# A change to a kernel

A Trainium2 kernel in Tile for eight cores. Each change is traced through the code before it is run; then its result is given, and at the end why.

## The inputs

From the reference program:

~~~python
kernel_name = 'mk_adj_resnorm_d2_adj_256_fabafa'
def setup_float32(seed: int = 0):
    np.random.seed(seed)
    _w = jnp.asarray
    def _rec_inputs():
        import jax
        import jax.numpy as jnp
        _gk = jax.random.key(0)
        x = -0.0002928 + 1 * jax.random.normal(jax.random.fold_in(_gk, 1), (16, 1024, 256), jnp.float32)
        _a = jax.random.bernoulli(jax.random.fold_in(_gk, 2), 0.03125, (1024, 1024))
        _a = jnp.logical_or(_a, jnp.swapaxes(_a, -1, -2))
        _a = jnp.logical_or(_a, jnp.eye(1024, dtype=bool))
        _af = _a.astype(jnp.float32)
        _af = _af * jax.random.uniform(jax.random.fold_in(_gk, 3), (1024, 1024), jnp.float32, 0.05, 5.06092)
        adj = _af
        return x, adj
    x, adj = _rec_inputs()
    def _L0_gnn_setup():
        import jax, jax.numpy as jnp
        import numpy as np
        HEADS = 4
        key = jax.random.key(0)
        k1, k2, k3 = jax.random.split(key, 3)
        B, N, C = (16, 1024, 256)
        x = jax.random.normal(k1, (B, N, C), dtype=jnp.float32)
        para = jnp.ones((1, C, 32, 32), dtype=jnp.float32)
        adj = jax.random.normal(k2, (N, N), dtype=jnp.float32)
        kv_w = jax.random.normal(k3, (C, 2 * C), dtype=jnp.float32) * 0.02
        return {'x': x, 'para': para, 'adj': adj, 'kv_w': kv_w}
    _L0_gnn_all = _L0_gnn_setup()
    _L0_gnn_in = {k: v for k, v in _L0_gnn_all.items() if k in ('para', 'kv_w', )}
    del _L0_gnn_all
    def _L1_gnn_setup():
        import jax, jax.numpy as jnp
        import numpy as np
        EPS = 1e-05
        def _batchnorm(x, gamma, beta):
            mu = jnp.mean(x, axis=0)
            var = jnp.var(x, axis=0)
            return (x - mu) * jax.lax.rsqrt(var + EPS) * gamma + beta
        key = jax.random.key(0)
        ks = jax.random.split(key, 4)
        b, n, d, h, o = (32, 2048, 256, 512, 256)
        features = jax.random.normal(ks[0], (b, n, d), dtype=jnp.float32)
        A = jax.random.uniform(ks[1], (n, n), dtype=jnp.float32)
        lim1 = float(np.sqrt(6.0 / (d + h)))
        W1 = jax.random.uniform(ks[2], (h, d), minval=-lim1, maxval=lim1, dtype=jnp.float32)
        b1 = jnp.zeros((h,), jnp.float32)
        lim2 = float(np.sqrt(6.0 / (h + o)))
        W2 = jax.random.uniform(ks[3], (o, h), minval=-lim2, maxval=lim2, dtype=jnp.float32)
        b2 = jnp.zeros((o,), jnp.float32)
        g1 = jnp.ones((h,), jnp.float32)
        be1 = jnp.zeros((h,), jnp.float32)
        g2 = jnp.ones((o,), jnp.float32)
        be2 = jnp.zeros((o,), jnp.float32)
        return {'features': features, 'A': A, 'W1': W1, 'b1': b1, 'g1': g1, 'be1': be1, 'W2': W2, 'b2': b2, 'g2': g2, 'be2': be2}
    _L1_gnn_all = _L1_gnn_setup()
    _L1_gnn_in = {k: v for k, v in _L1_gnn_all.items() if k in ('W1', 'b1', 'g1', 'be1', 'W2', 'b2', 'g2', 'be2', )}
    del _L1_gnn_all
    return {
        "x": x,
        "adj": adj,
        "L0_gnn_para": _L0_gnn_in["para"],
        "L0_gnn_kv_w": _L0_gnn_in["kv_w"],
        "L1_gnn_W1": _L1_gnn_in["W1"],
        "L1_gnn_b1": _L1_gnn_in["b1"],
        "L1_gnn_g1": _L1_gnn_in["g1"],
        "L1_gnn_be1": _L1_gnn_in["be1"],
        "L1_gnn_W2": _L1_gnn_in["W2"],
        "L1_gnn_b2": _L1_gnn_in["b2"],
        "L1_gnn_g2": _L1_gnn_in["g2"],
        "L1_gnn_be2": _L1_gnn_in["be2"],
    }
def setup_inputs():
    return {k: jnp.asarray(v).astype(jnp.bfloat16) for k, v in setup_float32(0).items()}
~~~

## The kernel

This version passes the check below. Parts that the changes do not touch are left out, as marked.

~~~python
from contextlib import ExitStack
import numpy as np
from concourse import dve_ops, mybir
from concourse.kernels.custom_comms.operand import DstId, remote_transfer
from concourse.libnrt import (
    TRN2_NUM_CORES_PER_NODE,
    PhysicalAddress,
    get_dma_mask_from_physical,
    logical_to_physical_core_id,
)
from concourse.masks import make_identity
NODE = TRN2_NUM_CORES_PER_NODE
BF = mybir.dt.bfloat16
F32 = mybir.dt.float32
ACT = mybir.ActivationFunctionType
ALU = mybir.AluOpType
AX = mybir.AxisListType
B = 2
N = 1024
C = 256
T = 8
H = 4
HD = 64
HID = 512
EPS = 1e-5
FMAX = 3.4028234e38
SM_SCALE = 1.0 * (1.0 + 1e-6) / (np.sqrt(HD) + 1e-6)
PIECES = (2, 2, 4, 4, 4)
WARM1 = 12
BUDGET = 520
FILL = 700
def input_shard_spec():
    return {"x": (("core_a", "core_b", "hbm"), None, None)}
def kernel(tc, ins, outs):
    nc = tc.nc
    out = outs[0]
    x_d, adj_d = ins["x"], ins["adj"]
    ET = mybir.EngineType
    with tc.sbuf_pool(name="keep", bufs=1) as keep, ExitStack() as pstack, ExitStack() as astack:
        psx = astack.enter_context(tc.psum_pool(name="psx", bufs=2))
        pso = astack.enter_context(tc.psum_pool(name="pso", bufs=1))
        psm = astack.enter_context(tc.psum_pool(name="psm", bufs=2))
        def misc(shape=(128, 512)):
            return psm.tile(list(shape), F32, name="misc")
        def xtile():
            return psx.tile([128, 2, 512], F32, name="X")
        def otile():
            return pso.tile([128, 2, 512], F32, name="O")
        ident = keep.tile([128, 128], BF, name="ident")
        make_identity(nc, ident[:])
        eps_t = keep.tile([128, 1], F32, name="eps_t")
        nc.vector.memset(eps_t[:], EPS)
        x1 = keep.tile([128, B, T, C], BF, name="x1")
        W1T = keep.tile([128, 2, HID], BF, name="W1T")
        W2T = keep.tile([128, 4, C], BF, name="W2T")
        g1 = keep.tile([128, 4], BF, name="g1")
        be1 = keep.tile([128, 4], BF, name="be1")
        g2 = keep.tile([128, 2], BF, name="g2")
        be2 = keep.tile([128, 2], BF, name="be2")
        hraw = keep.tile([128, 4, B, N], BF, name="hraw")
        st1 = keep.tile([128, 4, 2 * B, 6], F32, name="st1")
        with tc.sbuf_pool(name="early", bufs=1) as ep, tc.sbuf_pool(name="work", bufs=2) as wp:
            xs = ep.tile([128, B, T, C], BF, name="xs")
            xT = ep.tile([128, B, 2, N], BF, name="xT")
            adj = ep.tile([128, T, N], BF, name="adj")
            AT = ep.tile([128, T, N], BF, name="AT")
            para = ep.tile([128, 2, N], BF, name="para")
            kvw = ep.tile([128, 2, 2 * C], BF, name="kvw")
            kT = ep.tile([128, B, 2, N], BF, name="kT")
            qT = ep.tile([128, B, 2, N], BF, name="qT")
            va = ep.tile([128, B, T, H, HD + 1], BF, name="va")
            att = ep.tile([128, B, T, C], BF, name="att")
            fs = ep.tile([128, B, T, C], BF, name="fs")
            aggT = ep.tile([128, B, 2, N], BF, name="aggT")
            drow = ep.tile([128, N], F32, name="drow")
            rec = ep.tile([128, B, 4, 2, 2, 2], F32, name="rec")
# ... lines 77 to 97 left out
            invc = ep.tile([128, 128], BF, name="invc")
            nc.vector.memset(invc[:], 1.0 / C)
            onec = ep.tile([128, 1], BF, name="onec")
# ... lines 101 to 103 left out
            mhalf = ep.tile([128, T], F32, name="mhalf")
            nc.vector.memset(mhalf[:], -0.5)
            ones_f = ep.tile([128, 128], F32, name="ones_f")
            nc.gpsimd.memset(ones_f[:], 1.0)
            nc.gpsimd.memset(va[:, :, :, :, HD : HD + 1], 1.0)
            cn = ep.tile([128, B, T], F32, name="cn")
            ncn = ep.tile([128, B, T], F32, name="ncn")
            nc1 = ep.tile([128, T], F32, name="nc1")
            crow, chalf, W = {}, {}, {}
            def utile(t):
                return hraw[:, t % 4, :, :].rearrange("p b n -> p (b n)").bitcast(F32)
            def mm(out_ap, lhsT, rhs, start, stop):
                nc.tensor.matmul(out_ap, lhsT=lhsT, rhs=rhs, start=start, stop=stop)
            def rowmean(ps_ap, b, hf):
                for k in range(2):
                    mm(ps_ap, invc[:], xT[:, b, k, hf * 512 : (hf + 1) * 512], k == 0, k == 1)
            def colmean(pc, b, neg):
                for t in range(T):
                    for k in range(2):
                        mm(
                            pc[:, t : t + 1], xT[:, b, k, t * 128 : (t + 1) * 128], invc[:, 0:1],
                            t == 0 and k == 0, t == T - 1 and k == 1,
                        )
                nc.vector.tensor_copy(cn[:, b, :], pc[:, 0:T])
                nc.vector.tensor_scalar(out=ncn[:, b, :], in0=pc[:, 0:T], scalar1=neg, scalar2=None, op0=ALU.mult)
            def q_evac(b, ct, n0, n1, ps_ap):
                nc.vector.custom_op(
                    dve_ops.TENSOR_MUL_SAT, out=qT[:, b, ct, n0:n1], in0=ps_ap, in1=para[:, ct, n0:n1], s0=FMAX, s1=0.0
                )
            def kT_mm(ps_ap, b, hp, n0, n1):
                for k in range(2):
                    mm(ps_ap, kvw[:, k, hp * 128 : (hp + 1) * 128], xT[:, b, k, n0:n1], k == 0, k == 1)
            def v_piece(b, t2):
                ps = misc((128, 2, C))
                for i in range(2):
                    for k in range(2):
                        mm(
                            ps[:, i, :], xT[:, b, k, (2 * t2 + i) * 128 : (2 * t2 + i + 1) * 128],
                            kvw[:, k, C : 2 * C], i == 0 and k == 0, i == 1 and k == 1,
                        )
                evac(va[:, b, 2 * t2 : 2 * t2 + 2, :, 0:HD], ps[:].rearrange("p t (h d) -> p t h d", h=H))
                yield 526
            def kT_piece(b, hp, hf):
                ps = misc()
                kT_mm(ps[:], b, hp, hf * 512, hf * 512 + 512)
                evac(kT[:, b, hp, hf * 512 : hf * 512 + 512], ps[:])
                yield 526
            def u0_abs(t):
                u = utile(t)
                nc.scalar.activation(out=u, in_=crow[0][:], func=ACT.Abs, bias=ncn[:, 0, t : t + 1])
                return u, -1.0, 0.0
            def u0_min(t):
                u = utile(t)
                nc.vector.scalar_tensor_tensor(
                    out=u, in0=crow[0][:], scalar=cn[:, 0, t : t + 1], in1=chalf[0][:], op0=ALU.min, op1=ALU.subtract
                )
                return u, 2.0, ncn[:, 0, t : t + 1]
            def w0_sig(u, sc, bias):
                sg = wp.tile([128, N], BF, name="sg", bufs=4)
                nc.scalar.activation(out=sg[:], in_=u, func=ACT.Sigmoid, scale=sc, bias=bias)
                return sg
            def w0_mult(t, sg, eng):
                W[0, t] = wp.tile([128, N], BF, name="W", bufs=9)
                eng.tensor_tensor(out=W[0, t][:], in0=sg[:], in1=adj[:, t, :], op=ALU.mult)
            U1 = {}
            def u1_tile(t, how):
                u = utile(t)
                if how == "pool":
                    nc.gpsimd.tensor_scalar(
                        out=u, in0=crow[1][:], scalar1=cn[:, 1, t : t + 1], scalar2=2.0, op0=ALU.min, op1=ALU.mult
                    )
                    nc.gpsimd.tensor_tensor(out=u, in0=u, in1=crow[1][:], op=ALU.subtract)
                    U1[t] = (u, 0.5, ncn[:, 1, t : t + 1])
                else:
                    nc.scalar.activation(out=u, in_=crow[1][:], func=ACT.Abs, bias=nc1[:, t : t + 1])
                    U1[t] = (u, -0.5, 0.0)
            deg = ep.tile([128, T], F32, name="deg")
            dinv = ep.tile([128, T], F32, name="dinv")
            nd = fs[:, 1, 0:4, :].rearrange("p t (a c) -> p (t a) c", a=2)
            ddm = aggT[:, 1, :, :].rearrange("p d n -> p (d n)").bitcast(F32).rearrange("p (t c) -> p t c", t=T)
            noti = ep.tile([128, 128], BF, name="noti")
            nc.gpsimd.tensor_scalar(out=noti[:], in0=ident[:], scalar1=-1.0, scalar2=1.0, op0=ALU.mult, op1=ALU.add)
            def diag_blocks():
                for t in range(T):
                    blk = AT[:, t, t * 128 : (t + 1) * 128]
                    nc.gpsimd.tensor_tensor(out=nd[:, t, :], in0=blk, in1=noti[:], op=ALU.mult)
                for t in range(T):
                    blk = AT[:, t, t * 128 : (t + 1) * 128]
                    nc.gpsimd.tensor_tensor(out=blk, in0=blk, in1=ident[:], op=ALU.add)
            def degrees():
                pd = misc()
                for t in range(T):
                    for k in range(T):
                        mm(pd[:, t : t + 1], adj[:, k, t * 128 : (t + 1) * 128], onec[:], t == 0 and k == 0, False)
                    for k in range(T):
                        src = nd[:, t, :] if k == t else AT[:, k, t * 128 : (t + 1) * 128]
                        mm(pd[:, t : t + 1], src, onec[:], False, t == T - 1 and k == T - 1)
                    yield 460
                nc.vector.tensor_scalar(out=deg[:], in0=pd[:, 0:T], scalar1=1.0, scalar2=None, op0=ALU.add)
                nc.gpsimd.tensor_tensor(out=dinv[:], in0=deg[:], in1=mhalf[:], op=ALU.pow)
                yield 0
                for t in range(T):
                    nc.vector.tensor_scalar(
                        out=ddm[:, t, :], in0=ident[:], scalar1=dinv[:, t : t + 1], scalar2=None, op0=ALU.mult
                    )
            def drow_piece(hf):
                pr = misc()
                for i in range(4):
                    mm(pr[:, i * 128 : (i + 1) * 128], ones_f[:], ddm[:, 4 * hf + i, :], i == 0, i == 3)
                    if i % 2:
                        yield 500
                nc.vector.tensor_copy(drow[:, hf * 512 : (hf + 1) * 512], pr[:])
            def g1_piece(ct, hf):
                ps = misc()
                sl = slice(hf * 512, (hf + 1) * 512)
                for t in range(T):
                    mm(ps[:], xs[:, 1, t, ct * 128 : (ct + 1) * 128], W[1, t][:, sl], t == 0, t == T - 1)
                    if t % 2 == 1:
                        yield 526
                q_evac(1, ct, hf * 512, hf * 512 + 512, ps[:])
            def agg_mm(ps_ap, b, dt, nh, m0, m1):
                for mt in range(m0, m1):
                    mm(
                        ps_ap, fs[:, b, mt, dt * 128 : (dt + 1) * 128], AT[:, mt, nh * 512 : (nh + 1) * 512],
                        mt == 0, mt == T - 1,
                    )
            def agg_evac(b, dt, nh, ps_ap):
                sl = slice(nh * 512, (nh + 1) * 512)
                nc.vector.tensor_tensor(out=aggT[:, b, dt, sl], in0=ps_ap, in1=drow[:, sl], op=ALU.mult)
            def agg_piece(b, dt, nh):
                ps = misc()
                for m in range(0, T, 2):
                    agg_mm(ps[:], b, dt, nh, m, m + 2)
                    yield 526
                agg_evac(b, dt, nh, ps[:])
            def h_mm(ps_ap, b, ht, nh):
                for k in range(2):
                    mm(ps_ap, W1T[:, k, ht * 128 : (ht + 1) * 128], aggT[:, b, k, nh * 512 : (nh + 1) * 512], k == 0, k == 1)
            def h_piece(b, ht, nh):
                ps = misc()
                h_mm(ps[:], b, ht, nh)
                sl = slice(nh * 512, (nh + 1) * 512)
                evac(
                    hraw[:, ht, b, sl], ps[:],
                    (620, lambda: nc.vector.bn_stats(st1[:, ht, b * 2 + nh, :], hraw[:, ht, b, sl])),
                )
                yield 526
            def ln1_stats(b, nq):
                ts2 = slice(nq * 2, nq * 2 + 2)
                nc.vector.tensor_tensor(out=att[:, b, ts2, :], in0=att[:, b, ts2, :], in1=xs[:, b, ts2, :], op=ALU.add)
                s6 = wp.tile([128, 2, 6], F32, name="s6")
                mv = wp.tile([128, 2, 2], F32, name="mv")
                for i in range(2):
                    nc.vector.bn_stats(s6[:, i, :], att[:, b, nq * 2 + i, :])
                for i in range(2):
                    nc.vector.bn_aggr(mv[:, i, :], s6[:, i, :])
                return mv
            def ln1_apply(b, nq, dst, mv, sc, eng):
                for i in range(2):
                    t = nq * 2 + i
                    eng.tensor_scalar(
                        out=dst[:, b, t, :], in0=att[:, b, t, :], scalar1=mv[:, i, 0:1], scalar2=sc[:, i : i + 1],
                        op0=ALU.subtract, op1=ALU.mult,
                    )
            def ln1(b, nq):
                cell = {}
                def stats():
                    mv = cell["mv"] = ln1_stats(b, nq)
                    ve = wp.tile([128, 2], F32, name="ve")
                    nc.gpsimd.tensor_scalar(out=ve[:], in0=mv[:, :, 1], scalar1=EPS, scalar2=None, op0=ALU.add)
                    rs = cell["rs"] = wp.tile([128, 2], F32, name="rs")
                    nc.gpsimd.tensor_tensor(out=rs[:], in0=ve[:], in1=mhalf[:, 0:2], op=ALU.pow)
                    rd = cell["rd"] = wp.tile([128, 2], F32, name="rd")
                    nc.gpsimd.tensor_tensor(out=rd[:], in0=rs[:], in1=dinv[:, nq * 2 : nq * 2 + 2], op=ALU.mult)
                def apply():
                    ln1_apply(b, nq, fs, cell["mv"], cell["rd"], nc.vector)
                    ln1_apply(b, nq, x1, cell["mv"], cell["rs"], nc.gpsimd)
                return [(1250, stats), (0, None), (0, None), (520, apply)]
            def ln1_last(b, nq):
                mv = ln1_stats(b, nq)
                rs = wp.tile([128, 2], F32, name="rs")
                nc.scalar.activation(out=rs[:], in_=mv[:, :, 1], func=ACT.Sqrt, bias=eps_t[:, 0:1])
                nc.vector.reciprocal(rs[:], rs[:])
                rd = wp.tile([128, 2], F32, name="rd")
                nc.vector.tensor_tensor(out=rd[:], in0=rs[:], in1=dinv[:, nq * 2 : nq * 2 + 2], op=ALU.mult)
                ln1_apply(b, nq, fs, mv, rd, nc.vector)
                ln1_apply(b, nq, x1, mv, rs, nc.gpsimd)
            groups = [(b, 2 * h2 + i, hp) for b in range(B) for h2 in range(2) for hp in range(2) for i in range(2)]
            units = [g + (mp,) for g in groups for mp in range(4)]
            NU = len(units)
            Xs, Ps, Os = {}, {}, {}
            def S(u):
                b, nq, hp, mp = units[u]
                Xs[u] = xtile()
                for i in range(2):
                    mt = 2 * mp + i
                    for j in range(2):
                        pj = slice(j * 64, (j + 1) * 64)
                        mm(
                            Xs[u][:, j, i * 256 : (i + 1) * 256], kT[pj, b, hp, mt * 128 : (mt + 1) * 128],
                            qT[pj, b, hp, nq * 256 : (nq + 1) * 256], True, True,
                        )
            def EXP(u):
                Ps[u] = wp.tile([128, 2, 512], BF, name="P", bufs=6)
                nc.scalar.activation(
                    out=Ps[u][:], in_=Xs.pop(u)[:], func=ACT.Exp, scale=SM_SCALE * (2.0 if units[u][0] == 0 else 1.0)
                )
            def PV(u):
                b, nq, hp, mp = units[u]
                if (b, nq, hp, mp) == (0, 0, 0, 0) or (b == 1 and mp == 0):
                    Os[0] = otile()
                o, P = Os[0], Ps.pop(u)
                w_ = 4 * (HD + 1)
                r = rec[:, b, nq, hp, :, :]
                to = att[:, b, nq * 2 : nq * 2 + 2, hp * 128 : (hp + 1) * 128].rearrange("p t (j d) -> p j t d", j=2)
                if b == 0:
                    bank_ = (u // 4) % 2
                    for i in range(2):
                        for j in range(2):
                            for nt in range(2):
                                c0_ = (2 * j + nt) * (HD + 1)
                                mm(
                                    o[:, bank_, c0_ : c0_ + HD + 1], P[:, j, i * 256 + nt * 128 : i * 256 + (nt + 1) * 128],
                                    va[:, b, 2 * mp + i, 2 * hp + j, :],
                                    mp == 0 and i == 0 and j == 0 and nt == 0, mp == 3 and i == 1 and j == 1 and nt == 1,
                                )
                    sums = o[:, bank_, 0:w_].rearrange("p (j t d) -> p j t d", j=2, t=2)
                else:
                    for i in range(2):
                        for j in range(2):
                            for nt in range(2):
                                for half in range(2):
                                    pj = slice(half * 64, (half + 1) * 64)
                                    c0_ = (2 * j + nt) * (HD + 1)
                                    mm(
                                        o[:, half, c0_ : c0_ + HD + 1],
                                        P[pj, j, i * 256 + nt * 128 : i * 256 + (nt + 1) * 128],
                                        va[pj, b, 2 * mp + i, 2 * hp + j, :],
                                        mp == 0 and i == 0 and j == 0 and nt == 0,
                                        mp == 3 and i == 1 and j == 1 and nt == 1,
                                    )
                if mp == 3:
                    if b == 1:
                        ob = wp.tile([128, w_], F32, name="ob")
                        nc.vector.tensor_copy(ob[:], o[:, 1, 0:w_])
                        os_ = wp.tile([128, 2, 2, HD + 1], F32, name="os")
                        nc.vector.tensor_tensor(
                            out=os_[:].rearrange("p j t d -> p (j t d)"), in0=o[:, 0, 0:w_], in1=ob[:], op=ALU.add
                        )
                        sums = os_[:]
                    nc.vector.reciprocal(r, sums[:, :, :, HD])
                    nc.vector.tensor_tensor(
                        out=to, in0=sums[:, :, :, 0:HD], in1=r.unsqueeze(3).broadcast_to([128, 2, 2, HD]), op=ALU.mult
                    )
                    if hp == 1 and (b, nq) != (1, 3):
                        fill.extend(ln1(b, nq))
            ABS0, ORDER0 = (0, 3, 6), (0, 2, 1, 3, 5, 4, 6, 7)
            with tc.manual_schedule(engines={ET.PE, ET.Activation, ET.DVE}):
# ... lines 362 to 370 left out
                crow[0] = wp.tile([128, N], F32, name="crow", bufs=1)
                chalf[0] = wp.tile([128, N], F32, name="chalf", bufs=1)
# ... lines 373 to 380 left out
                nc.vector.tensor_copy(kT[:, 0, 0, :], k0[:].rearrange("p h n -> p (h n)"))
                nc.vector.tensor_scalar(out=chalf[0][:], in0=crow[0][:], scalar1=0.5, scalar2=None, op0=ALU.mult)
                u[1] = u0_min(1)
                sg[0] = w0_sig(*u[0])
                sg[1] = w0_sig(*u[1])
                u[2] = u0_min(2)
                w0_mult(0, sg[0], nc.vector)
                w0_mult(1, sg[1], nc.gpsimd)
                sg[2] = w0_sig(*u[2])
                u[3] = u0_abs(3)
                u[4] = u0_min(4)
                w0_mult(2, sg[2], nc.vector)
                sg[3] = w0_sig(*u[3])
                sg[4] = w0_sig(*u[4])
                u[5] = u0_min(5)
                w0_mult(3, sg[3], nc.vector)
                w0_mult(4, sg[4], nc.gpsimd)
                sg[5] = w0_sig(*u[5])
                u[6] = u0_abs(6)
                u[7] = u0_min(7)
                w0_mult(5, sg[5], nc.vector)
                sg[6] = w0_sig(*u[6])
                sg[7] = w0_sig(*u[7])
                w0_mult(6, sg[6], nc.vector)
                w0_mult(7, sg[7], nc.vector)
                ga = xtile()
                gb = [misc() for _ in range(2)]
                acc = [[ga[:, 0, :], ga[:, 1, :]], [gb[0][:], gb[1][:]]]
                for i, t in enumerate(ORDER0):
                    for ct in range(2):
                        for hf in range(2):
                            mm(
                                acc[ct][hf], xs[:, 0, t, ct * 128 : (ct + 1) * 128],
                                W[0, t][:, hf * 512 : (hf + 1) * 512], i == 0, i == T - 1,
                            )
                q_evac(0, 0, 0, 512, acc[0][0])
                q_evac(0, 0, 512, 1024, acc[0][1])
                S(0)
                S(1)
                q_evac(0, 1, 512, 1024, acc[1][1])
                evac_on_act = False
                def evac(out_ap, ps, then=None):
                    def on_act():
                        nc.scalar.copy(out=out_ap, in_=ps)
                        if then:
                            fill.append(then)
                    if evac_on_act and not act_jobs:
                        act_jobs.append(on_act)
                    else:
                        nc.vector.tensor_copy(out_ap, ps)
                        if then:
                            fill.append(then)
                def flush_act():
                    for j in act_jobs:
                        j()
                    act_jobs.clear()
                fill, act_jobs = [], []
                bg = []
                def mean1():
                    pc = misc()
                    colmean(pc, 1, -0.5)
                    nc.vector.tensor_scalar(out=nc1[:], in0=cn[:, 1, :], scalar1=-1.0, scalar2=None, op0=ALU.mult)
                    yield 400
                    crow[1] = wp.tile([128, N], F32, name="crow", bufs=1)
                    chalf[1] = wp.tile([128, N], F32, name="chalf", bufs=1)
                    for hf in range(2):
                        pc = misc()
                        sl = slice(hf * 512, hf * 512 + 512)
                        for k in range(2):
                            mm(pc[:], invc[:], xT[:, 1, k, sl], k == 0, k == 1)
                        nc.vector.tensor_copy(crow[1][:, sl], pc[:])
                        yield 526
                    nc.vector.tensor_scalar(out=chalf[1][:], in0=crow[1][:], scalar1=0.5, scalar2=None, op0=ALU.mult)
                for t2 in range(4):
                    bg.append((0, 2 * (t2 // 2), v_piece(0, t2)))
                bg.append((0, 2, mean1()))
                for hf in range(2):
                    bg.append((0, 4, kT_piece(0, 1, hf)))
                bg.append((4, 10, degrees()))
                for hf in range(2):
                    bg.append((0, 28, kT_piece(1, 0, hf)))
                for hf in range(2):
                    bg.append((14, 24, drow_piece(hf)))
                for t2 in range(4):
                    bg.append((10, 30, v_piece(1, t2)))
                for hf in range(2):
                    bg.append((24, 28 + 16 * hf, g1_piece(0, hf)))
                    if hf == 0:
                        for h2 in range(2):
                            bg.append((24, 36, kT_piece(1, 1, h2)))
                    bg.append((24, 36 + 16 * hf, g1_piece(1, hf)))
                for nh in range(2):
                    for dt in range(2):
                        bg.append((38, NU, agg_piece(0, dt, nh)))
                for nh in range(2):
                    for ht in range(4):
                        bg.append((38, NU, h_piece(0, ht, nh)))
                budget = 0.0
                def pull(u, add):
                    nonlocal budget
                    budget = min(budget + add, 1500)
                    while bg and (bg[0][1] <= u or (budget > 0 and bg[0][0] <= u)):
                        if bg[0][0] == 24 and len(w1_done) < T:
                            if bg[0][1] > u:
                                break
                            while len(w1_done) < T:
                                f = fill.pop(0)[1]
                                if f:
                                    f()
                        try:
                            budget -= next(bg[0][2])
                        except StopIteration:
                            bg.pop(0)
                fbudget = 0.0
                def refill(add):
                    nonlocal fbudget
                    fbudget = min(fbudget + add, 2000)
                    while fill and fbudget > 0:
                        cost, f = fill.pop(0)
                        if f is None:
                            break
                        f()
                        fbudget -= cost
                def u1_half(t, hf):
                    sl = slice(hf * 512, (hf + 1) * 512)
                    if hf == 0:
                        U1[t] = (utile(t), 1.0, ncn[:, 1, t : t + 1])
                    nc.vector.scalar_tensor_tensor(
                        out=U1[t][0][:, sl], in0=crow[1][:, sl], scalar=cn[:, 1, t : t + 1], in1=chalf[1][:, sl],
                        op0=ALU.min, op1=ALU.subtract,
                    )
                    if hf == 1:
                        u1_done.add(t)
                def tanh1(t):
                    uu, sc, bias = U1[t]
                    TH[t] = wp.tile([128, N], F32, name="th")
                    nc.scalar.activation(out=TH[t][:], in_=uu, func=ACT.Tanh, scale=sc, bias=bias)
                    fill[:0] = [(660, lambda hf=hf: w1_half(t, hf)) for hf in range(2)]
                def w1_half(t, hf):
                    sl = slice(hf * 512, (hf + 1) * 512)
                    if hf == 0:
                        W[1, t] = wp.tile([128, N], BF, name="W", bufs=9)
                    nc.vector.scalar_tensor_tensor(
                        out=W[1, t][:, sl], in0=TH[t][:, sl], scalar=1.0, in1=adj[:, t, sl], op0=ALU.add, op1=ALU.mult
                    )
                    if hf == 1:
                        w1_done.add(t)
                TH, w1_done, u1_done, u1_queued = {}, set(), set(), set()
                how1 = ("dve", "dve", "pool", "dve", "pool", "act", "pool", "dve")
                when1 = {6: 0, 8: 1, 10: 2, 14: 3, 16: 4, 18: 5, 22: 6, 24: 7}
                diag_blocks()
                for u in range(0, NU + 2, 2):
                    if u == 4:
                        u1_tile(2, "pool")
                    if u == 10:
                        u1_tile(4, "pool")
                    if u == 14:
                        u1_tile(6, "pool")
                    for t in [when1[v] for v in (u + 4, u + 5) if v in when1] if u >= 4 else [0]:
                        if u >= 4 and how1[t] == "dve" and t not in u1_queued:
                            u1_queued.add(t)
                            fill[:0] = [(660, lambda t=t, hf=hf: u1_half(t, hf)) for hf in range(2)]
                    if u == 4:
                        u1_queued.add(0)
                        fill[:0] = [(660, lambda hf=hf: u1_half(0, hf)) for hf in range(2)]
                    if u < NU:
                        EXP(u)
                    if u in when1:
                        t = when1[u]
                        if how1[t] == "act":
                            u1_tile(t, "act")
                        while not (how1[t] != "dve" or t in u1_done) or len(TH) - len(w1_done) > 1:
                            f = fill.pop(0)[1]
                            if f:
                                f()
                        tanh1(t)
                    flush_act()
                    if u + 2 < NU:
                        S(u + 2)
                    if u >= 2:
                        PV(u - 1)
                    evac_on_act = u >= 28
                    refill(2 * FILL)
                    pull(u, 2 * BUDGET)
                    if u < NU:
                        EXP(u + 1)
                    if u + 3 < NU:
                        S(u + 3)
                    if u < NU:
                        PV(u)
                    if u == 0:
                        q_evac(0, 1, 0, 512, acc[1][0])
                while bg or fill or act_jobs:
                    while bg:
                        for _ in bg[0][2]:
                            pass
                        bg.pop(0)
                    for j in act_jobs:
                        j()
                    act_jobs.clear()
                    while fill:
                        f = fill.pop(0)[1]
                        if f:
                            f()
                astack.close()
                ps8 = pstack.enter_context(tc.psum_pool(name="ps8", bufs=8))
                def bank(shape=(128, 512)):
                    return ps8.tile(list(shape), F32, name="bank")
                ag = {(dt, nh): bank() for nh in range(2) for dt in range(2)}
                for mt in range(6):
                    for nh in range(2):
                        for dt in range(2):
                            agg_mm(ag[dt, nh][:], 1, dt, nh, mt, mt + 1)
                ln1_last(1, 3)
                for nh in range(2):
                    for mt in range(6, T):
                        for dt in range(2):
                            agg_mm(ag[dt, nh][:], 1, dt, nh, mt, mt + 1)
                    for dt in range(2):
                        agg_evac(1, dt, nh, ag[dt, nh][:])
                for nh in range(2):
                    for ht in range(4):
                        ps = bank()
                        h_mm(ps[:], 1, ht, nh)
                        nc.vector.bn_stats(st1[:, ht, 2 + nh, :], ps[:])
                        nc.scalar.copy(out=hraw[:, ht, 1, nh * 512 : (nh + 1) * 512], in_=ps[:])
        def keep_warm(n, src):
            ps = bank()
            for i in range(n):
                nc.tensor.matmul(ps[:], lhsT=ident[:], rhs=src, start=i == 0, stop=i == n - 1)
        def exchange(st, nt, name):
            trip = keep.tile([128, nt, 3], F32, name=f"trip{name}")
            mv = keep.tile([128, nt, 2], F32, name=f"mv{name}")
            nc.gpsimd.memset(trip[:], float(B * N))
            for i in range(nt):
                nc.vector.bn_aggr(mv[:, i, :], st[:, i, :, :])
            nc.vector.tensor_copy(trip[:, :, 1], mv[:, :, 0])
            nc.vector.tensor_scalar(out=trip[:, :, 2], in0=mv[:, :, 1], scalar1=float(B * N), scalar2=None, op0=ALU.mult)
            slots = keep.tile([128, 8, nt, 3], F32, name=f"slots{name}")
            with tc.collective(replica_groups=[list(range(8))], shared_outs=[slots[:]], sems=1) as cc:
                inc = cc.remote_dma_broadcast_einops(
                    slots[:].rearrange("p r n k -> p r (n k)"), trip[:].rearrange("p n k -> p (n k)"),
                    remote_sem=cc.sems[0], repeat="R p f -> S p R f",
                )
                cc.wait_inc(cc.sems[0], inc, acquire=[slots[:]])
            gm = keep.tile([128, nt, 2], F32, name=f"gm{name}")
            for i in range(nt):
                nc.vector.bn_aggr(gm[:, i, :], slots[:, :, i, :])
            return gm
        def scale_shift(gm, g, be, nt, name):
            sd = keep.tile([128, nt], F32, name=f"sd{name}")
            nc.scalar.activation(out=sd[:], in_=gm[:, :, 1], func=ACT.Sqrt, bias=eps_t[:, 0:1])
            nc.vector.reciprocal(sd[:], sd[:])
            s = keep.tile([128, nt], F32, name=f"s{name}")
            tn = keep.tile([128, nt], F32, name=f"t{name}")
            nc.vector.tensor_tensor(out=s[:], in0=sd[:], in1=g[:], op=ALU.mult)
            nc.vector.tensor_tensor(out=tn[:], in0=gm[:, :, 0], in1=s[:], op=ALU.mult)
            nc.vector.tensor_tensor(out=tn[:], in0=tn[:], in1=be[:], op=ALU.subtract)
            return s, tn
# ... lines 640 to 642 left out
        with tc.sbuf_pool(name="late", bufs=1) as lp, tc.sbuf_pool(name="lw", bufs=4) as lw:
            npc = len(PIECES)
            off = [sum(PIECES[:i]) for i in range(npc)]
            near = [lp.tile([128, 3, PIECES[i], C], BF, name=f"near{i}") for i in range(npc)]
            far = [lp.tile([128, 4, PIECES[i], C], BF, name=f"far{i}") for i in range(npc)]
            hr = lp.tile([128, 4, B, N], BF, name="hr")
            oraw = lp.tile([128, 2, B * N], BF, name="oraw")
            yT = lp.tile([128, 2, B * N], BF, name="yT")
            fin = [lp.tile([128, PIECES[i], C], BF, name=f"fin{i}") for i in range(npc)]
            st2 = lp.tile([128, 2, 4, 6], F32, name="st2")
            hv = hraw[:].rearrange("p h b n -> p h (b n)")
            hrv = hr[:].rearrange("p h b n -> p h (b n)")
            t1 = keep.tile([128, 4], F32, name="t1")
            nc.vector.tensor_scalar(out=t1[:], in0=tn1[:], scalar1=-1.0, scalar2=None, op0=ALU.mult)
            def relu_chunk(ch):
                sl = slice(ch * 512, (ch + 1) * 512)
                for ht in range(4):
                    if ht == 3:
# ... lines 661 to 663 left out
                        )
                    else:
                        nc.vector.tensor_scalar(
                            out=hrv[:, ht, sl], in0=hv[:, ht, sl], scalar1=s1[:, ht : ht + 1],
# ... lines 668 to 688 left out
            ) as cc:
                for pc in range(npc):
# ... lines 691 to 696 left out
                    for q in range(PIECES[pc] // 2):
                        ps2 = bank((128, 2, C))
                        s6 = lw.tile([128, 2, 6], F32, name="s6l")
                        mv = lw.tile([128, 2, 2], F32, name="mvl")
# ... lines 701 to 705 left out
                        for i in range(2):
                            for ot in range(2):
                                nc.tensor.matmul(
                                    ps2[:, i, ot * 128 : (ot + 1) * 128],
                                    lhsT=yT[:, ot, (t0 + i) * 128 : (t0 + i + 1) * 128], rhs=ident[:], start=False,
                                    stop=(i == 1 and ot == 1),
                                )
                        for i in range(2):
# ... lines 714 to 716 left out
                        sd = lw.tile([128, 2], F32, name="sdl")
                        nm = lw.tile([128, 2], F32, name="nml")
# ... lines 719 to 728 left out
                for arm in tc.SwitchCoreId([mybir.EngineType.Pool], n=2 * NODE):
# ... lines 730 to 740 left out
                    for i in range(npc):
                        cc.remote_dma_fused(
                            [
                                remote_transfer(
                                    dst_ids=[DstId(rid=pa.rid, pnc=pa.pnc)], dma_engine_mask=mask,
                                    remote_sem=cc.sems[2 * i + rank // 4].sem, src=fin[i][:],
                                    dst=near[i][:, rank - 1, :, :] if rank < 4 else far[i][:, rank - 4, :, :],
                                )
                            ]
# ... lines 750 to 752 left out
            def put(i, ranks):
                for r in ranks:
                    src = fin[i][:] if r == 0 else near[i][:, r - 1, :, :] if r < 4 else far[i][:, r - 4, :, :]
                    nc.sync.dma_start(out=ov[:, r, off[i] : off[i] + PIECES[i], :], in_=src)
            with tc.If(pid == 0), tc.manual_schedule(engines={ET.SP}):
# ... lines 758 to 767 left out
def recv_total(arm, ranks):
    lg0 = arm.logical % NODE - arm.logical % 8
    dst = logical_to_physical_core_id(lg0, arm.node_id_4, trn_type="TRN2")
    total = 0
    for r in ranks:
        src = logical_to_physical_core_id(lg0 + r, arm.node_id_4, trn_type="TRN2")
        total += bin(get_dma_mask_from_physical(src, dst)).count("1")
    return total
~~~

## The check

Each version is built for the chip and then run in the instruction-level simulator with its race detector on. The run must end, and the outputs must be finite and agree with the reference within bounds. A version can fail by a data race, a semaphore race, a deadlock, NaN or inf, wrong values, a read of memory that it has not written, or a refusal by the build. The simulator fills memory that was never written with NaN and refuses most reads of bytes that still belong to an earlier tile. Tile gives a tile its slot at its first write; tiles of one tag take their slots in the order in which the code first writes them, while other ready work may be reordered; a deadlock over slots is found when the kernel is built.

## Change 1, to the kernel above

~~~diff
--- before.py
+++ after.py
@@ -27,7 +27,7 @@
 SM_SCALE = 1.0 * (1.0 + 1e-6) / (np.sqrt(HD) + 1e-6)
 PIECES = (2, 2, 4, 4, 4)
 WARM1 = 12
-BUDGET = 520
+BUDGET, BUDGET1 = 520, 640
 FILL = 700
 def input_shard_spec():
     return {"x": (("core_a", "core_b", "hbm"), None, None)}
@@ -201,11 +201,14 @@
                     yield 460
                 nc.vector.tensor_scalar(out=deg[:], in0=pd[:, 0:T], scalar1=1.0, scalar2=None, op0=ALU.add)
                 nc.gpsimd.tensor_tensor(out=dinv[:], in0=deg[:], in1=mhalf[:], op=ALU.pow)
-                yield 0
+                fill.extend([(0, None)] * 3 + [(1600, dinv_diagonals)])
+            def dinv_diagonals():
                 for t in range(T):
                     nc.vector.tensor_scalar(
                         out=ddm[:, t, :], in0=ident[:], scalar1=dinv[:, t : t + 1], scalar2=None, op0=ALU.mult
                     )
+                dd_done.append(1)
+            dd_done = []
             def drow_piece(hf):
                 pr = misc()
                 for i in range(4):
@@ -423,18 +426,18 @@
                     def on_act():
                         nc.scalar.copy(out=out_ap, in_=ps)
                         if then:
-                            fill.append(then)
+                            lazy.append(then)
                     if evac_on_act and not act_jobs:
                         act_jobs.append(on_act)
                     else:
                         nc.vector.tensor_copy(out_ap, ps)
                         if then:
-                            fill.append(then)
+                            lazy.append(then)
                 def flush_act():
                     for j in act_jobs:
                         j()
                     act_jobs.clear()
-                fill, act_jobs = [], []
+                fill, lazy, act_jobs = [], [], []
                 bg = []
                 def mean1():
                     pc = misc()
@@ -453,22 +456,22 @@
                     nc.vector.tensor_scalar(out=chalf[1][:], in0=crow[1][:], scalar1=0.5, scalar2=None, op0=ALU.mult)
                 for t2 in range(4):
                     bg.append((0, 2 * (t2 // 2), v_piece(0, t2)))
-                bg.append((0, 2, mean1()))
+                bg.append((0, 4, mean1()))
                 for hf in range(2):
                     bg.append((0, 4, kT_piece(0, 1, hf)))
-                bg.append((4, 10, degrees()))
+                bg.append((4, 8, degrees()))
                 for hf in range(2):
                     bg.append((0, 28, kT_piece(1, 0, hf)))
                 for hf in range(2):
-                    bg.append((14, 24, drow_piece(hf)))
+                    bg.append((14, 26, drow_piece(hf), lambda: dd_done))
                 for t2 in range(4):
                     bg.append((10, 30, v_piece(1, t2)))
                 for hf in range(2):
-                    bg.append((24, 28 + 16 * hf, g1_piece(0, hf)))
+                    bg.append((24, 28 + 16 * hf, g1_piece(0, hf), lambda: len(w1_done) == T))
                     if hf == 0:
                         for h2 in range(2):
                             bg.append((24, 36, kT_piece(1, 1, h2)))
-                    bg.append((24, 36 + 16 * hf, g1_piece(1, hf)))
+                    bg.append((24, 36 + 16 * hf, g1_piece(1, hf), lambda: len(w1_done) == T))
                 for nh in range(2):
                     for dt in range(2):
                         bg.append((38, NU, agg_piece(0, dt, nh)))
@@ -480,10 +483,10 @@
                     nonlocal budget
                     budget = min(budget + add, 1500)
                     while bg and (bg[0][1] <= u or (budget > 0 and bg[0][0] <= u)):
-                        if bg[0][0] == 24 and len(w1_done) < T:
+                        if len(bg[0]) > 3 and not bg[0][3]():
                             if bg[0][1] > u:
                                 break
-                            while len(w1_done) < T:
+                            while not bg[0][3]():
                                 f = fill.pop(0)[1]
                                 if f:
                                     f()
@@ -499,6 +502,10 @@
                         cost, f = fill.pop(0)
                         if f is None:
                             break
+                        f()
+                        fbudget -= cost
+                    while not fill and lazy and fbudget > 0:
+                        cost, f = lazy.pop(0)
                         f()
                         fbudget -= cost
                 def u1_half(t, hf):
@@ -525,24 +532,16 @@
                     )
                     if hf == 1:
                         w1_done.add(t)
-                TH, w1_done, u1_done, u1_queued = {}, set(), set(), set()
+                TH, w1_done, u1_done = {}, set(), set()
                 how1 = ("dve", "dve", "pool", "dve", "pool", "act", "pool", "dve")
-                when1 = {6: 0, 8: 1, 10: 2, 14: 3, 16: 4, 18: 5, 22: 6, 24: 7}
+                when1 = {10: 0, 12: 1, 14: 2, 16: 3, 18: 4, 20: 5, 24: 6, 26: 7}
                 diag_blocks()
                 for u in range(0, NU + 2, 2):
-                    if u == 4:
-                        u1_tile(2, "pool")
-                    if u == 10:
-                        u1_tile(4, "pool")
-                    if u == 14:
-                        u1_tile(6, "pool")
-                    for t in [when1[v] for v in (u + 4, u + 5) if v in when1] if u >= 4 else [0]:
-                        if u >= 4 and how1[t] == "dve" and t not in u1_queued:
-                            u1_queued.add(t)
-                            fill[:0] = [(660, lambda t=t, hf=hf: u1_half(t, hf)) for hf in range(2)]
-                    if u == 4:
-                        u1_queued.add(0)
-                        fill[:0] = [(660, lambda hf=hf: u1_half(0, hf)) for hf in range(2)]
+                    if u in (6, 12, 16):
+                        u1_tile({6: 2, 12: 4, 16: 6}[u], "pool")
+                    t = when1.get(u + 4)
+                    if t is not None and how1[t] == "dve":
+                        fill[:0] = [(660, lambda t=t, hf=hf: u1_half(t, hf)) for hf in range(2)]
                     if u < NU:
                         EXP(u)
                     if u in when1:
@@ -559,9 +558,9 @@
                         S(u + 2)
                     if u >= 2:
                         PV(u - 1)
-                    evac_on_act = u >= 28
+                    evac_on_act = 28 <= u < NU - 2
                     refill(2 * FILL)
-                    pull(u, 2 * BUDGET)
+                    pull(u, 2 * BUDGET if u < 28 else 2 * BUDGET1)
                     if u < NU:
                         EXP(u + 1)
                     if u + 3 < NU:
@@ -570,18 +569,13 @@
                         PV(u)
                     if u == 0:
                         q_evac(0, 1, 0, 512, acc[1][0])
-                while bg or fill or act_jobs:
-                    while bg:
-                        for _ in bg[0][2]:
-                            pass
-                        bg.pop(0)
-                    for j in act_jobs:
-                        j()
-                    act_jobs.clear()
-                    while fill:
-                        f = fill.pop(0)[1]
-                        if f:
-                            f()
+                flush_act()
+                for e in bg:
+                    for _ in e[2]:
+                        pass
+                for _, f in fill:
+                    if f:
+                        f()
                 astack.close()
                 ps8 = pstack.enter_context(tc.psum_pool(name="ps8", bufs=8))
                 def bank(shape=(128, 512)):
@@ -592,6 +586,8 @@
                         for dt in range(2):
                             agg_mm(ag[dt, nh][:], 1, dt, nh, mt, mt + 1)
                 ln1_last(1, 3)
+                for _, f in lazy:
+                    f()
                 for nh in range(2):
                     for mt in range(6, T):
                         for dt in range(2):
~~~

### Trace

1. Hunks in order.
- `BUDGET, BUDGET1 = 520, 640`: a second pull allowance.
- `degrees`: `yield 0` goes. The `ddm` writes move to `dinv_diagonals`, queued in `fill` behind three `(0, None)` entries, which sets `dd_done`.
- `evac`: `then` jobs (bn_stats into `st1`) go to `lazy`.
- `bg`: mean1 deadline 2→4, degrees 10→8, drow 24→26 with a condition, and g1 with a condition.
- `pull`: waits on `bg[0][3]` instead of on `w1_done`.
- `refill`: drains `lazy` when `fill` is empty.
- `when1` moves to 10..26, and the U1 queueing is rewritten (`utile` slots in `hraw`).
- `evac_on_act = 28 <= u < NU - 2`; `pull` adds 1280 from u=28.
- The tail drain is rewritten; `lazy` is drained after `ln1_last(1, 3)`.

2. mean1 at deadline 4. `crow[1]` and `chalf[1]` must exist before the first U1 work. `u1_tile(2)` is at u=6, and the halves of t=0 are queued at u=6 (`when1.get(10)`). At pull(4), `bg[0][1] <= u` forces mean1 to its end. Closed by that condition.
kT(0,1) also has deadline 4; its first reader is S(8) at u=6. The v_piece(0) deadlines are unchanged.

3. degrees and `dinv`. Its end is forced at pull(8). The first `ln1` is queued by PV(11) at u=12 and reads `dinv`, which was issued before it. `dinv_diagonals` is a name of the enclosing function, and `dd_done` is bound before the loop runs. NU is 64.

4. The `fill` queue by hand, since `drow` now depends on it. `refill(1400)` caps at 2000.
- u=6: u1 halves of t=0, 2000→680. u=8: those of t=1, 2000→680. pull(8) then appends N,N,N,D (D = `dinv_diagonals`).
- u=10: `tanh1(0)` puts two w1 halves in front; 2000→680, then one None breaks. Left: N,N,D.
- u=12: u1 halves of t=3 and w1 halves of t=1 go in front, four jobs: 1340, 680, 20, -640. Stop; the ln1 of PV(11) stands behind D.
- u=14: w1 of t=2: 760→100→-560. u=16: 840→-480. u=18: 920→-400. u=20: 1000→-320. u=22 (u1 of t=7): 1080→-240. u=24: 1160→-160. u=26: 1240→-80.
So front insertions use every allowance, and D has not run when pull(26) begins. `w1_done` holds all eight by then.

5. Does this starve `bg`? The `budget` by hand:
- u=0: 1040, two v pieces, -12. u=2: 1028, two v pieces, -24.
- u=4: 1016; mean1 (400+526+526) and two kT forced: -1488.
- u=6: -448, degrees not yet due. u=8: 592, degrees forced, 8×460=3680: -3088.
- u=10: -2048. u=12: -1008. u=14: 32, kT(1,0) first half: -494.
- u=16: 546, kT(1,0) second half: 20. The head is drow (14, 26), `dd_done` is empty and 26 > 16, so `break`.
- u=18 to u=24: the same `break`; the budget climbs to the cap of 1500. Nothing behind drow moves.
- u=26: 1500. The deadline has come: `while not bg[0][3]()` pops N,N,D. Two drow pieces cost 4×500: -500. The head becomes v_piece(1,0), deadline 30, not due.

6. What must be done by u=30? g1_piece(0,0) has deadline 28 but stands behind four v_piece(1) entries of deadline 30. `pull` examines only `bg[0]`, so the 28 cannot act until those are popped.
- pull(28): -500+1280 = 780. v_piece(1,0): 254, popped. v_piece(1,1): -272. The head's deadline 30 > 28 and the budget is negative, so the loop ends.
g1_piece(0,0) has not started at the end of u=28.

7. Who reads its result first? `groups` has eight entries for b=0, so units 0..31 are b=0 and unit 32 is (1, 0, 0, 0). At u=30 the body runs `EXP(30)`, `flush_act()`, then `S(u + 2)` = S(32), all before `pull(30)`. S(32) reads `qT[pj, 1, 0, 0:256]` as rhs. Among the printed lines, b=1 of `qT` is written only by `q_evac(1, ct, ...)` at the end of `g1_piece`, which comes in pull(30) or later. No dependency can be traced from a read to a write that the code issues afterwards; the later write only becomes a write after the read. The other operand, `kT[:, 1, 0]`, was written at u=14 and u=16.
The left-out lines 77-97, 101-103 and 362-380 might touch `qT`; nothing printed indicates a fill of b=1, and even a fill would give wrong scores.

8. Is this bound to occur? The budgets are constants evaluated while the code is written out, so the order is the same in every build. PE is under `manual_schedule`, so S(32) stays ahead of g1's matmuls. `qT` is a single buffer in `early`, its slot taken by the b=0 writes, so the b=1 half is unwritten bytes. In the simulator those bytes hold the NaN fill.

9. Remaining places. Three h pieces can now run in one pull with one evacuation deferred to Activation, behind EXP(u+2): the third can take the `misc` slot that the second's DVE copy frees. EXP(u+2) needs S(u+2) and a `P` slot that an earlier PV frees, both earlier on PE, so no cycle. The deferred kT(1,1) copy comes out in `flush_act` before S(40) at u=38.
`evac_on_act` is false from u=62, so the tail drain adds no job to `act_jobs`. `lazy` is drained before `exchange` reads `st1`. The `ddm` alias in `aggT[:, 1]` is read by drow by u=26, long before the b=1 aggregation writes it.
The U1 tiles in `hraw` (t%4) are finished by u=26, before h pieces may start (38 at the earliest).

10. Weighing. The fault of steps 5 to 7 is certain on every schedule: S(32) multiplies the b=1 half of `qT` before any printed line writes it. The forecast is a read of never-written memory, met at the first unit of the second batch; NaN would be the same fault seen one step later.

Verdict before the run: it reads memory that it has not written, or goes out of bounds (chance of passing: 4 in 100).

### Result

The version read memory that it had not written, or went out of bounds.

~~~text
concourse.bass_interp.WorkerFailure: Worker process crashed during simulation: 1 (exit code 1), 2 (exit code 1), 3 (exit code 1), 4 (exit code 1), 5 (exit code 1), 6 (exit code 1), 7 (exit code 1), 8 (exit code 1)
Worker 1 raised RuntimeError: Attempt to read data for sbuf tensor qT_135 (id: 24) accessed memory that's uninitialized
(The other workers' errors are in this exception's `raised`, and on stderr.)
~~~

## Trying a fix

Steps 5 to 7 found this: workers 1 to 8 crash, and worker 1's uninitialized `qT_135` is the b=1 half read by S(32). The v_piece(1) deadline must stop masking the 28 behind it; 26 does so before `evac_on_act` begins at 28.

~~~diff
--- before.py
+++ after.py
@@ -466,5 +466,5 @@
                     bg.append((14, 26, drow_piece(hf), lambda: dd_done))
                 for t2 in range(4):
-                    bg.append((10, 30, v_piece(1, t2)))
+                    bg.append((10, 26, v_piece(1, t2)))
                 for hf in range(2):
                     bg.append((24, 28 + 16 * hf, g1_piece(0, hf), lambda: len(w1_done) == T))
~~~

pull(26) now forces both drow pieces and all four v pieces, and pull(28) runs g1_piece(0,0) with its q_evac before S(32). The budget falls to -3428, so later g1 pieces rely on deadlines 36, 44 and 52, each ahead of its reader. The delayed ln1 queue issues its last b=0 apply at u=44, while the aggregation starts at pull(46). Slots rotate through DVE copies. A hidden ordering fault remains the smaller risk. Chance of passing: 88 in 100.

The patched version passed the check.

The patch cures the fault: the run passed, with `g1_piece(0, 0)` forced at u=28, before S(32); on a chip the patched version was not run. It gives up some spreading of Tensor work, since two drow and four v pieces now come in one pull; the rest of change 1 stays. The pass does not prove the forecast's budget figures or the margin between u=44 and pull(46) singly. One point of the try was wrong: of the later `g1` pieces only the one with deadline 36 is forced. By the same count the other two end on budget, in pull(42) and pull(46), before their deadlines of 44 and 52.

## Why change 1 failed

The rule, that bytes be written before they are read, comes from the message; the order comes from the code. A dependency can only lead back to a write issued earlier, so S(32) has nothing in the b=1 half to wait for.

Before the change the v deadline was also 30, but ungated drow spent its budget from u=16, so the v pieces were gone by u=24. A chip would be harmed (not run): no printed write fills those bytes before S(32), so the scores would use leftovers.

The trace in hindsight. Steps 5 to 7 decided it, and a recount of the two budgets gives their figures again. Step 7 had left open whether the hidden lines fill `qT` for b=1; the message settles that some bytes read were never filled. The NaN that steps 8 and 10 mention did not come first.

The slot question of step 9 was closed by reasoning, and the build bears it out: a deadlock over slots is found when the kernel is built, and this version was built and reached the simulator. The patched version passed with only the v deadline moved, so the gates and the rest of the new schedule could stay.

To carry over. When jobs in a head-only queue gain a gate or a later deadline, recount the budget by hand. Check that every job ahead of an urgent one is run, by the budget or by its own deadline, early enough for the urgent job to be issued before the first reader of its result.
